# A change to a kernel

A Trainium2 kernel in Tile. Each change is traced through the code before it is run; then its result is given, and at the end why.

## The inputs

From the reference program:

~~~python
kernel_name = 'mk_flamingo_gated_d1_seqx_r2_ee6b0b'
~~~

The reference program's inputs, by name, type and shape:

~~~text
x: float32 [32, 100, 512]
ctx_1024: float32 [32, 722, 512]
mask_BxS2_bk1: bool [32, 722]
g_xattn: float32 [1]
g_ffn: float32 [1]
L0_xattn_W: float32 [512, 512]
L0_xattn_final_v: float32 [1, 512]
L0_ffn_clip_x: float32 [1]
L0_ffn_clip_down: float32 [1]
L0_ffn_w_gate: float32 [1408, 512]
L0_ffn_w_up: float32 [1408, 512]
L0_ffn_w_down: float32 [512, 1408]
~~~

## The kernel

This version passes the check below.

~~~python
import math
from contextlib import ExitStack
from functools import partial
import concourse.bass as bass
import concourse.tile as tile
from concourse import mybir
from concourse.masks import make_identity
from concourse._compat import with_exitstack
F32 = mybir.dt.float32
F32R = mybir.dt.float32r
BF16 = mybir.dt.bfloat16
I32 = mybir.dt.int32
U8 = mybir.dt.uint8
AF = mybir.ActivationFunctionType
ALU = mybir.AluOpType
AX = mybir.AxisListType
PSUM = bass.MemoryType.PSUM
P = 128
B, S, D = 32, 100, 512
S2 = 722
NL = 4
FF = 1408
NFC = D // P
NIC = FF // P
GB = 4
NG = B // GB
NP = B // 2
TB = GB * S
NT = B * S
NTT = NT // P
LN_EPS = 1e-5
QMAX = 127.0
MAGIC = 12582912.0
MASKED = -1e30
def _plan():
    order = [r for g in range(NG) for r in (g, B // 2 - 1 - g, B // 2 + g, B - 1 - g)]
    caps = []
    for r in order:
        u = (B - r) / (B + 1)
        c = S2 // 4 * (u + 0.75 * math.sqrt(u * (1.0 - u) / (B + 2))) + 1.0
        caps.append(min(S2 // 4, 2 * math.ceil(c / 2)))
    return order, caps
ORDER, CAPS = _plan()
NKG = [sum(CAPS[g * GB : (g + 1) * GB]) for g in range(NG)]
KMAX = max(CAPS)
NX = 16
def first_key(i):
    return sum(CAPS[i // GB * GB : i])
class Common:
    def __init__(self, nc, **kw):
        self.nc = nc
        self.__dict__.update(kw)
    def ln_stats(self, pool, src, mv, b):
        nc = self.nc
        st = pool.tile([S, nc.vector.BN_STATS_DIM], F32, tag="bnst", name=f"bnst{b}")
        nc.vector.bn_stats(st, src)
        nc.vector.bn_aggr(mv[:, b, :], st)
    def ln_rstd(self, mv, rstd, b0, n):
        nc, sl = self.nc, slice(b0, b0 + n)
        nc.gpsimd.tensor_scalar(rstd[:, sl], mv[:, sl, 1], LN_EPS, 1.0, ALU.add, ALU.mult)
        nc.gpsimd.tensor_tensor(rstd[:, sl], rstd[:, sl], self.nhalf[:, :n], ALU.pow)
    def ln_apply(self, dst, src, mv, rstd, b):
        self.nc.vector.tensor_scalar(dst, src, mv[:, b, 0:1], rstd[:, b : b + 1], ALU.subtract, ALU.mult)
    def weight_tile(self, pool, ps, src, row0, width, scale_col, dst):
        nc = self.nc
        pieces = [(c, min(D, width - c)) for c in range(0, width, D)]
        name = f"{dst.name}_{row0}"
        ws, wqs, inv = {}, {}, {}
        def load(k):
            c, n = pieces[k]
            ws[k] = pool.tile([P, n], F32, tag="wnat", bufs=4, name=f"wn_{name}_{c}")
            nc.sync.dma_start(out=ws[k], in_=src[row0 : row0 + P, c : c + n])
        def scale():
            big = pool.tile([P, len(pieces)], F32, tag="wbig", name=f"wb_{name}")
            for k in range(len(pieces)):
                nc.vector.tensor_reduce(big[:, k : k + 1], ws[k], AX.X, ALU.max, apply_absolute_value=True)
            if len(pieces) > 1:
                nc.vector.tensor_reduce(big[:, 0:1], big, AX.X, ALU.max)
            nc.vector.tensor_scalar_mul(scale_col, big[:, 0:1], 1.0 / QMAX)
            inv[0] = pool.tile([P, 1], F32, tag="winv", name=f"wi_{name}")
            nc.vector.reciprocal(inv[0], scale_col)
        def quantise(k):
            c, n = pieces[k]
            w = ws.pop(k)
            wqs[k] = pool.tile([P, n], BF16, tag="wq", bufs=4, name=f"wq_{name}_{c}")
            nc.gpsimd.tensor_scalar(w, w, inv[0], MAGIC, ALU.mult, ALU.add)
            nc.gpsimd.tensor_scalar(wqs[k], w, -MAGIC, 1.0, ALU.add, ALU.mult)
        def transpose(k):
            c0, m = pieces[k][0] // P, pieces[k][1] // P
            wq = wqs.pop(k)
            tp = ps.tile([P, m, P], BF16, tag="misc", name=f"wtp_{name}_{c0}")
            for c in range(m):
                nc.tensor.transpose(tp[:, c, :], wq[:, c * P : (c + 1) * P], self.identb)
            nc.scalar.copy(dst[:, c0 : c0 + m, row0 : row0 + P], tp)
        return load, scale, [(partial(quantise, k), partial(transpose, k)) for k in range(len(pieces))]
    def x2_prep(self, pool, ps, xn, i):
        nc = self.nc
        tp = ps.tile([P, NFC, S], F32, tag="misc", name=f"x2tp{i}")
        for c in range(NFC):
            nc.tensor.transpose(tp[:, c, :], xn[:, c * P : (c + 1) * P], self.ident[:S, :S])
        t = pool.tile([P, NFC * S], F32, tag="xs2", name=f"xs2_{i}")
        tp = tp.rearrange("p c s -> p (c s)")
        nc.scalar.copy(t, tp)
        nc.vector.tensor_reduce(self.amax[:, i : i + 1], tp, AX.X, ALU.max, apply_absolute_value=True)
        return lambda: nc.sync.dma_start(out=self.xn2_dram[bass.ds(self.batch(i), 1)].rearrange("o p n -> p (o n)"), in_=t)
    def weight_work(self):
        c = self
        work = [(c.w_gate, i * P, D, c.sg[:, i : i + 1], c.wgT) for i in range(NIC)]
        work += [(c.w_up, i * P, D, c.su[:, i : i + 1], c.wuT) for i in range(NIC)]
        work += [(c.w_down, i * P, FF, c.sd[:, i : i + 1], c.wdT) for i in range(NFC)]
        return work
def general_attention(tc, cm):
    nc = tc.nc
    KC = (S2 + P - 1) // P
    KLAST = S2 - (KC - 1) * P
    NFULL = (KC - 1) * P
    HALVES = ((0, 362), (362, 360))
    with ExitStack() as es:
        p2 = es.enter_context(tc.tile_pool(name="gp2", bufs=2))
        ps_k = es.enter_context(tc.tile_pool(name="gps_k", bufs=2, space=PSUM))
        ps_1 = es.enter_context(tc.tile_pool(name="gps_1", bufs=1, space=PSUM))
        wT = p2.tile([P, NFC, D], F32, name="wT", bufs=1)
        nc.sync.dma_start(out=wT, in_=cm.w_t.rearrange("(c p) h -> p c h", p=P))
        ctxT, vnat, msk, qT, kT, prob, pv, sums = ({} for _ in range(8))
        xr = cm.xr
        def load_x(g):
            for i in range(g * GB, (g + 1) * GB):
                cm.load_x(i)
        def load_ctx(b):
            v = cm.batch(b)
            c = p2.tile([P, S2 * NFC], F32, tag="ctxT", name=f"gctxT{b}")
            nc.sync.dma_start(out=c, in_=cm.ctx_t[bass.ds(v, 1)].rearrange("o p n -> p (o n)"))
            m = p2.tile([S, S2], U8, tag="mask", name=f"gmask{b}")
            nc.sync.dma_start(out=m, in_=cm.mask[bass.ds(v, 1), :].to_broadcast([S, S2]))
            t = p2.tile([P, KC, D], F32, tag="vnat", name=f"gvnat{b}")
            nc.sync.dma_start(out=t[:, : KC - 1, :],
                              in_=cm.ctx_nat[bass.ds(v, 1), :NFULL, :].rearrange("o (c p) d -> p (o c) d", p=P))
            nc.sync.dma_start(out=t[:KLAST, KC - 1, :],
                              in_=cm.ctx_nat[bass.ds(v, 1), NFULL:, :].rearrange("o p d -> p (o d)"))
            ctxT[b], msk[b], vnat[b] = c.rearrange("p (k c e) -> p k c e", c=NFC, e=2), m, t
        def ln1(g):
            for j in range(GB):
                cm.ln_stats(p2, xr[g * GB + j], cm.mv1, g * GB + j)
            cm.ln_rstd(cm.mv1, cm.rstd1, g * GB, GB)
        def ln2(g):
            cm.ln_rstd(cm.mv2, cm.rstd2, g * GB, GB)
            for j in range(GB):
                b = g * GB + j
                cm.ln_apply(xr[b], xr[b], cm.mv2, cm.rstd2, b)
                cm.x2_prep(p2, ps_1, xr[b], b)()
        def q_pair(pr):
            xnT = p2.tile([P, NFC, 2 * S], F32, tag="xnT", name=f"gxnT{pr}", bufs=1)
            for j in range(2):
                b = 2 * pr + j
                xn = p2.tile([S, D], F32, tag="xn", name=f"gxn{b}")
                cm.ln_apply(xn, xr[b], cm.mv1, cm.rstd1, b)
                tp = ps_1.tile([P, NFC, S], F32, tag="misc", name=f"gxtp{b}")
                for c in range(NFC):
                    nc.tensor.transpose(tp[:, c, :], xn[:, c * P : (c + 1) * P], cm.ident[:S, :S])
                nc.scalar.copy(xnT[:, :, j * S : (j + 1) * S], tp)
            q = p2.tile([P, NL, 2 * S], F32, tag="qT", name=f"gqT{pr}")
            for lp in range(NL // 2):
                qp = ps_1.tile([P, 2, 2 * S], F32, tag="misc", name=f"gqp{pr}_{lp}")
                for k in range(2):
                    l = 2 * lp + k
                    for c in range(NFC):
                        nc.tensor.matmul(qp[:, k, :], wT[:, c, l * P : (l + 1) * P], xnT[:, c, :],
                                         start=(c == 0), stop=(c == NFC - 1))
                for k in range(2):
                    l = 2 * lp + k
                    nc.vector.tensor_scalar(q[:, l, :], qp[:, k, :], 0.0, cm.fv[:, l : l + 1], ALU.max, ALU.mult)
            qT[pr] = q
        def k_proj(b, l):
            k = p2.tile([P, S2], F32, tag="kT", name=f"gkT{b}_{l}", bufs=3)
            for k0, n in HALVES:
                kp = ps_k.tile([P, n], F32, tag="kp", name=f"gkp{b}_{l}_{k0}")
                for c in range(NFC):
                    nc.tensor.matmul(kp, wT[:, c, l * P : (l + 1) * P],
                                     ctxT[b][:, k0 // 2 : (k0 + n) // 2, c, :],
                                     start=(c == 0), stop=(c == NFC - 1))
                if k0 == 0:
                    nc.scalar.activation(k[:, :n], kp, AF.Relu)
                else:
                    nc.vector.tensor_scalar_max(k[:, k0:], kp, 0.0)
            kT[b, l] = k
        def scores(b, l):
            k, pr = kT.pop((b, l)), b // 2
            sp = ps_1.tile([S, 2, 512], F32, tag="sc", name=f"gsc{b}_{l}")
            e = p2.tile([S, S2], F32, tag="prob", name=f"gprob{b}_{l}", bufs=3)
            for a, (k0, n) in enumerate(HALVES):
                nc.tensor.matmul(sp[:, a, :n], qT[pr][:, l, (b % 2) * S : (b % 2 + 1) * S], k[:, k0 : k0 + n],
                                 start=True, stop=True)
            for a, (k0, n) in enumerate(HALVES):
                nc.vector.scalar_tensor_tensor(e[:, k0 : k0 + n], msk[b][:, k0 : k0 + n], MASKED, sp[:, a, :n],
                                               ALU.mult, ALU.add)
            nmax = p2.tile([S, 1], F32, tag="nmax", name=f"gnmax{b}_{l}")
            nc.vector.tensor_reduce(nmax, e, AX.X, ALU.max, negate=True)
            if l == 0:
                sums[b] = p2.tile([S, NL], F32, tag="sums", name=f"gsums{b}")
            nc.scalar.activation(e, e, AF.Exp, bias=nmax, accum_out=sums[b][:, l : l + 1])
            prob[b, l] = e
        def prob_t(b, l):
            e = prob.pop((b, l))
            tp = ps_1.tile([P, 2, 512], F32, tag="pT", name=f"gpT{b}_{l}")
            eT = p2.tile([P, KC, S], F32, tag="eT", name=f"geT{b}_{l}")
            for c in range(KC - 1):
                nc.tensor.transpose(tp[:, 0, c * S : (c + 1) * S], e[:, c * P : (c + 1) * P], cm.ident[:S, :S])
            nc.tensor.transpose(tp[:KLAST, 1, :S], e[:, (KC - 1) * P :], cm.ident[:S, :S])
            nc.vector.tensor_copy(eT[:, : KC - 1, :].rearrange("p c s -> p (c s)"), tp[:, 0, : (KC - 1) * S])
            nc.scalar.copy(eT[:KLAST, KC - 1, :], tp[:KLAST, 1, :S])
            return eT
        def attend(b, l, eT):
            if l == 0:
                pv[b] = ps_1.tile([S, D], F32, tag="pv", name=f"gpv{b}")
            cols = slice(l * P, (l + 1) * P)
            for c in range(KC):
                kc = P if c < KC - 1 else KLAST
                nc.tensor.matmul(pv[b][:, cols], eT[:kc, c, :], vnat[b][:kc, c, cols],
                                 start=(c == 0), stop=(c == KC - 1))
            if l == NL - 1:
                r = p2.tile([S, NL], F32, tag="r", name=f"gr{b}")
                nc.vector.reciprocal(r, sums.pop(b))
                nc.vector.tensor_scalar_mul(r, r, cm.tanh_x[:S])
                for ll in range(NL):
                    cols = slice(ll * P, (ll + 1) * P)
                    nc.vector.scalar_tensor_tensor(xr[b][:, cols], pv[b][:, cols], r[:, ll : ll + 1], xr[b][:, cols],
                                                   ALU.mult, ALU.add)
                nc.sync.dma_start(out=cm.x2_dram[bass.ds(cm.batch(b), 1)].rearrange("o s d -> s (o d)"), in_=xr[b])
                cm.ln_stats(p2, xr[b], cm.mv2, b)
        weights = cm.weight_work()
        load_ctx(0)
        load_x(1)
        load_ctx(1)
        ln1(0)
        ln1(1)
        steps = [(b, l) for b in range(B) for l in range(NL)]
        n = len(steps)
        for i in range(n + 2):
            if i < n:
                b, l = steps[i]
                k_proj(b, l)
                if i == 0:
                    q_pair(0)
            eT = prob_t(*steps[i - 2]) if i >= 2 else None
            if 1 <= i <= n:
                scores(*steps[i - 1])
            if i >= 2:
                pb, pl = steps[i - 2]
                attend(pb, pl, eT)
                if pl == NL - 1:
                    if pb + 2 < B:
                        load_ctx(pb + 2)
                    if pb % GB == GB - 1:
                        g = pb // GB
                        ln2(g)
                        if g + 2 < NG:
                            load_x(g + 2)
                            ln1(g + 2)
            if i < n:
                if b % 2 == 1 and l == 1 and b // 2 + 1 < B // 2:
                    q_pair(b // 2 + 1)
                elif weights and b >= 2:
                    load, scale, parts = cm.weight_tile(p2, ps_1, *weights.pop(0))
                    for k in range(len(parts)):
                        load(k)
                    scale()
                    for part in parts:
                        for step in part:
                            step()
        assert not weights
def short_attention(tc, cm):
    nc = tc.nc
    with ExitStack() as es:
        p2 = es.enter_context(tc.tile_pool(name="w2", bufs=2))
        ps = es.enter_context(tc.tile_pool(name="wps", bufs=2, space=PSUM))
        nmask = p2.tile([B, KMAX], BF16, name="nmask", bufs=1)
        cH, cL, xn1, xT, qT, kT, val, prob, xn2, store, bias = ({} for _ in range(11))
        xr = cm.xr
        def load_ctx(g):
            for i in range(g * GB, (g + 1) * GB):
                cm.load_ctx(i)
        def load_v(i):
            v, val[i] = cm.batch(i), []
            for c in range(chunks(i)):
                t = p2.tile([P, D], F32, tag="v", name=f"v{i}_{c}", bufs=11)
                k0 = S2 - (chunks(i) - c) * P
                nc.sync.dma_start(out=t, in_=cm.ctx_nat[bass.ds(v, 1), k0 : k0 + P, :].rearrange("o p d -> p (o d)"))
                val[i].append(t)
        def chunks(i):
            return (CAPS[i] + P - 1) // P
        def split_ctx(g, each=False):
            cH[g] = p2.tile([P, NFC, NKG[g]], F32R, tag="cH", name=f"cH{g}", bufs=1)
            cL[g] = p2.tile([P, NFC, NKG[g]], F32R, tag="cL", name=f"cL{g}", bufs=1)
            pieces = [(first_key(i), CAPS[i]) for i in range(g * GB, (g + 1) * GB)] if each else [(0, NKG[g])]
            for k0, n in pieces:
                r = cm.raw[:, k0 * NFC : (k0 + n) * NFC].rearrange("p (k c e) -> p c k e", c=NFC, e=2)
                H, L = (t[g][:, :, k0 : k0 + n].rearrange("p c (k e) -> p c k e", e=2) for t in (cH, cL))
                nc.scalar.copy(H, r)
                nc.vector.tensor_tensor(L, r, H.bitcast(F32), ALU.subtract)
        def normalise(dst, src, mv, rstd, i):
            nb = p2.tile([S, 1], F32, tag="nb", name=f"nb_{dst.name}", bufs=3)
            nc.vector.scalar_tensor_tensor(nb, mv[:, i, 0:1], -1.0, rstd[:, i : i + 1], ALU.mult, ALU.mult)
            nc.scalar.activation(dst, src, AF.Identity, bias=nb, scale=rstd[:, i : i + 1])
        def ln1(i, n):
            for k in range(i, i + n):
                cm.ln_stats(p2, xr[k], cm.mv1, k)
            cm.ln_rstd(cm.mv1, cm.rstd1, i, n)
        def x_apply(i):
            xn1[i] = p2.tile([S, D], F32, tag="xn", name=f"xn{i}")
            normalise(xn1[i], xr[i], cm.mv1, cm.rstd1, i)
        def x_prep(i):
            g, j = i // GB, i % GB
            if j == 0:
                xT[g] = tuple(p2.tile([P, NFC, TB], F32R, tag=f"xT{n}", name=f"xT{n}{g}", bufs=1) for n in "HL")
            xn = xn1.pop(i)
            tp = ps.tile([P, NFC, S], F32, tag="misc", name=f"xtp{i}")
            for c in range(NFC):
                nc.tensor.transpose(tp[:, c, :], xn[:, c * P : (c + 1) * P], cm.ident[:S, :S])
            H, L = (t[:, :, j * S : (j + 1) * S] for t in xT[g])
            nc.scalar.copy(H, tp)
            nc.vector.tensor_tensor(L, tp, H.bitcast(F32), ALU.subtract)
        def project(dst, l, H, L):
            cols = slice(l * P, (l + 1) * P)
            terms = [(w, t, c) for w, t in ((cm.wH, H), (cm.wL, H), (cm.wH, L)) for c in range(NFC)]
            for n, (w, t, c) in enumerate(terms):
                nc.tensor.matmul(dst, w[:, c, cols], t[:, c, :], start=(n == 0), stop=(n == len(terms) - 1))
        def q_proj(g, l):
            if l == 0:
                qT[g] = p2.tile([P, NL, TB], F32, tag="qT", name=f"qT{g}")
            qp = ps.tile([P, TB], F32, tag="kp", name=f"qp{g}_{l}")
            project(qp, l, *xT[g])
            nc.vector.tensor_scalar(qT[g][:, l, :], qp, 0.0, cm.fv[:, l : l + 1], ALU.max, ALU.mult)
        def k_proj(g, l):
            if l == 0:
                kT[g] = p2.tile([P, NL, NKG[g]], F32, tag="kT", name=f"kT{g}")
            kp = ps.tile([P, NKG[g]], F32, tag="kp", name=f"kp{g}_{l}")
            project(kp, l, cH[g], cL[g])
            nc.scalar.activation(kT[g][:, l, :], kp, AF.Relu)
        units = [(i, h0, NL // chunks(i)) for i in range(B) for h0 in range(0, NL, NL // chunks(i))]
        of_group = [[n for n, u in enumerate(units) if u[0] // GB == g] for g in range(NG)]
        def scores(n):
            i, h0, nh = units[n]
            g, j, c = i // GB, i % GB, CAPS[i]
            w, k0 = chunks(i) * P, first_key(i)
            sp = ps.tile([S, nh, w], F32, tag="sc", name=f"sc{n}")
            nc.tensor.matmul(sp[:, :, :c], cm.pick[:, i : i + 1].to_broadcast([B, S]),
                             nmask[:, KMAX - c :].rearrange("b (o k) -> b o k", o=1).to_broadcast([B, nh, c]),
                             start=True, stop=False)
            for h in range(nh):
                nc.tensor.matmul(sp[:, h, :c], qT[g][:, h0 + h, j * S : (j + 1) * S], kT[g][:, h0 + h, k0 : k0 + c],
                                 start=False, stop=(h == nh - 1))
            e = p2.tile([S, nh, w], F32, tag="e", name=f"e{n}", bufs=3)
            if c < w:
                nc.gpsimd.memset(e[:, :, : w - c], 0.0)
            nmax = p2.tile([S, nh], F32, tag="nmax", name=f"nmax{n}")
            nc.vector.tensor_reduce(nmax, sp[:, :, :c], AX.X, ALU.max, negate=True)
            sums = p2.tile([S, nh], F32, tag="sums", name=f"sums{n}", bufs=3)
            for h in range(nh):
                nc.scalar.activation(e[:, h, w - c :], sp[:, h, :c], AF.Exp, bias=nmax[:, h : h + 1],
                                     accum_out=sums[:, h : h + 1])
            prob[n] = e, sums
        def prob_t(n):
            e, sums = prob[n]
            e = e.rearrange("s h k -> s (h k)")
            tp = ps.tile([P, 4, S], F32, tag="pT", name=f"pT{n}", bufs=1)
            for c in range(4):
                nc.tensor.transpose(tp[:, c, :], e[:, c * P : (c + 1) * P], cm.ident[:S, :S])
            eT = p2.tile([P, 4, S], F32, tag="eT", name=f"eT{n}")
            nc.scalar.copy(eT, tp)
            r = p2.tile([S, units[n][2], 1], F32, tag="r", name=f"r{n}")
            nc.vector.reciprocal(r[:, :, 0], sums)
            nc.vector.tensor_scalar_mul(r, r, cm.tanh_x[:S])
            prob[n] = eT, r
        def attend(n):
            i, h0, nh = units[n]
            eT, r = prob.pop(n)
            m = chunks(i)
            pv = ps.tile([S, nh, P], F32, tag="pv", name=f"pv{n}", bufs=1)
            for h in range(nh):
                cols = slice((h0 + h) * P, (h0 + h + 1) * P)
                for c in range(m):
                    nc.tensor.matmul(pv[:, h, :], eT[:, h * m + c, :], val[i][c][:, cols],
                                     start=(c == 0), stop=(c == m - 1))
            t = p2.tile([S, nh, P], F32, tag="av", name=f"av{n}")
            nc.vector.tensor_tensor(t, pv, r.to_broadcast([S, nh, P]), ALU.mult)
            xs = xr[i][:, h0 * P : (h0 + nh) * P]
            nc.gpsimd.tensor_tensor(xs, xs, t.rearrange("s h d -> s (h d)"), ALU.add)
        def ln2(i):
            cm.ln_stats(p2, xr[i], cm.mv2, i)
            cm.ln_rstd(cm.mv2, cm.rstd2, i, 1)
        def x2_apply(i):
            xn2[i] = p2.tile([S, D], F32, tag="xn2", name=f"xn2_{i}")
            normalise(xn2[i], xr[i], cm.mv2, cm.rstd2, i)
        def x2_prep(i):
            store[i] = cm.x2_prep(p2, ps, xn2.pop(i), i)
        def store_x2(i):
            nc.sync.dma_start(out=cm.x2_dram[bass.ds(cm.batch(i), 1)].rearrange("o s d -> s (o d)"), in_=xr[i])
        def store_xn2(i):
            store.pop(i)()
        ev = []
        def at(time, fn, *a):
            ev.append((time, len(ev), fn, a))
        nc.vector.tensor_scalar_mul(nmask, cm.mrow[:, S2 - KMAX :], MASKED)
        at(-2.0, split_ctx, 0, True)
        for g in range(NG):
            t0 = 8.0 * g
            for l in range(NL):
                at(t0 + (4.5 if g == 0 else 0.5) + l, q_proj, g, l)
                at(t0 + (0.5 if g == 0 else 4.5) + l, k_proj, g, l)
            for j in range(GB):
                i = g * GB + j
                at(t0 + 3.2 + 1.6 * j, load_v, i)
                if g > 0:
                    at(t0 - 11.8 + 2 * j, cm.load_x, i)
                if j % 2 == 0:
                    at(t0 - 6.0 + 1.5 * j, ln1, i, 2)
                at(t0 - 5.0 + j, x_apply, i)
                at(t0 - 3.9 + j, x_prep, i)
            if g > 0:
                at(t0 + 0.1, split_ctx, g)
                at(t0 - 6.0, load_ctx, g)
            nu = len(of_group[g])
            for k, n in enumerate(of_group[g]):
                t = t0 + 8.05 + 8.0 * k / nu
                at(t, scores, n)
                at(t + 1.4, prob_t, n)
                at(t + 2.4, attend, n)
                if k + 1 == nu or units[of_group[g][k + 1]][0] != units[n][0]:
                    i = units[n][0]
                    at(t + 3.3, ln2, i)
                    at(t + 4.0, x2_apply, i)
                    at(t + 4.9, x2_prep, i)
                    at(t + 4.4, store_x2, i)
                    at(t + 5.6, store_xn2, i)
        work = cm.weight_work()
        pieces = sum((w[2] + D - 1) // D for w in work)
        t = 1.0
        for w in work:
            load, scale, steps = cm.weight_tile(p2, ps, *w)
            dt = 57.0 / pieces
            for k in range(len(steps)):
                at(t + k * dt, load, k)
            last = t + (len(steps) - 1) * dt
            at(last + 1.2, scale)
            for k, (quantise, transpose) in enumerate(steps):
                at(last + 1.6 + k * dt, quantise)
                at(last + 3.4 + k * dt, transpose)
            t += len(steps) * dt
        for _, _, fn, a in sorted(ev, key=lambda e: e[:2]):
            fn(*a)
@with_exitstack
def gated_xattn_ffn(ctx: ExitStack, tc: tile.TileContext, x, ctx_nat, ctx_t, mask, plan, g_xattn, g_ffn,
                    w_t, final_v, clip_x, clip_down, w_gate, w_up, w_down, out):
    nc = tc.nc
    const = ctx.enter_context(tc.tile_pool(name="const", bufs=1))
    dram = ctx.enter_context(tc.tile_pool(name="dram", bufs=1, space=bass.MemoryType.DRAM))
    x2_dram = dram.tile([B, S, D], F32, name="x2d", tag="x2d")
    xn2_dram = dram.tile([B, P, NFC * S], F32, name="xn2d", tag="xn2d")
    es_w = ExitStack()
    wgu = es_w.enter_context(tc.tile_pool(name="wgu", bufs=1, side="right"))
    wgT = wgu.tile([P, NFC, FF], BF16, name="wgT")
    wuT = wgu.tile([P, NFC, FF], BF16, name="wuT")
    wdT = const.tile([P, NIC, D], BF16, name="wdT")
    sg = const.tile([P, NIC], F32, name="sg")
    su = const.tile([P, NIC], F32, name="su")
    sd = const.tile([P, NFC], F32, name="sd")
    es_a = ExitStack()
    apool = es_a.enter_context(tc.tile_pool(name="att", bufs=1, side="right"))
    mrow = apool.tile([B, S2], U8, name="mrow")
    nc.sync.dma_start(out=mrow, in_=mask)
    pl = const.tile([B, 2 * B + 2], F32, name="plan")
    nc.scalar.dma_start(out=pl, in_=plan)
    place, caps, index, tie = pl[:, :B], pl[0:1, B : 2 * B], pl[:, 2 * B : 2 * B + 1], pl[:, 2 * B + 1 :]
    es_s = ExitStack()
    start = es_s.enter_context(tc.tile_pool(name="start", bufs=1))
    wT = start.tile([P, NFC, D], F32, name="wT")
    for l in range(NL):
        nc.scalar.dma_start(out=wT[:, :, l * P : (l + 1) * P],
                            in_=w_t[:, l * P : (l + 1) * P].rearrange("(c p) h -> p c h", p=P))
    back = start.tile([B, S2], F32, name="back")
    nc.gpsimd.iota(back, [[-1, S2]], base=S2, channel_multiplier=0, allow_small_or_imprecise_dtypes=True)
    ident = const.tile([P, P], F32, name="ident")
    make_identity(nc, ident)
    ones = const.tile([P, P], F32, name="ones")
    nc.vector.memset(ones, 1.0)
    keys = apool.tile([B, 1], F32, name="keys")
    nc.vector.scalar_tensor_tensor(back, mrow, 0.0, back, ALU.is_equal, ALU.mult)
    nc.vector.tensor_reduce(keys, back, AX.X, ALU.max)
    skey = apool.tile([B, 1], F32, name="skey")
    nc.vector.tensor_scalar(skey, keys, float(B), tie, ALU.mult, ALU.add)
    diag = apool.tile([B, B], F32, name="diag")
    nc.vector.tensor_scalar_mul(diag, ident[:B, :B], skey)
    perm = const.tile([1, B], I32, name="perm")
    fits = apool.tile([1, B], F32, name="fits")
    flag = apool.tile([1, 1], I32, name="flag")
    pick = apool.tile([B, B], BF16, name="pick")
    with tc.tile_pool(name="ps_0", bufs=1, space=PSUM) as ps_0:
        krow = ps_0.tile([B, B], F32, name="krow")
        nc.tensor.matmul(krow, ones[:B, :B], diag, start=True, stop=True)
        nc.vector.tensor_scalar(diag, krow, skey, None, ALU.is_gt)
        rank = apool.tile([B, 1], F32, name="rank")
        nc.vector.tensor_reduce(rank, diag, AX.X, ALU.add)
        nc.vector.tensor_scalar(diag, place, rank, None, ALU.is_equal)
        row = ps_0.tile([1, 2, B], F32, name="row")
        nc.tensor.matmul(row[:, 0, :], index, diag, start=True, stop=True)
        nc.tensor.matmul(row[:, 1, :], keys, diag, start=True, stop=True)
        nc.vector.tensor_copy(perm, row[:, 0, :])
        nc.vector.tensor_tensor(fits, row[:, 1, :], caps, ALU.is_le)
        nc.vector.scalar_tensor_tensor(fits, row[:, 1, :], 1.0, fits, ALU.is_ge, ALU.mult)
        nc.vector.tensor_reduce(flag, fits, AX.X, ALU.min)
    nc.vector.tensor_copy(pick, diag)
    regs = {}
    def batch(i):
        if i not in regs:
            regs[i] = nc.values_load(perm[0:1, i : i + 1], engines=[mybir.EngineType.SP], min_val=0, max_val=B - 1,
                                     skip_runtime_bounds_check_because="a batch's index, by its rank")
        return regs[i]
    raw_ctx = apool.tile([P, max(NKG) * NFC], F32, name="raw_ctx")
    xtiles = [apool.tile([S, D], F32, name=f"x{n}") for n in range(NX)]
    xr = {i: xtiles[i % NX] for i in range(B)}
    def load_ctx(i):
        k0, n = first_key(i) * NFC, CAPS[i] * NFC
        nc.sync.dma_start(out=raw_ctx[:, k0 : k0 + n],
                          in_=ctx_t[bass.ds(batch(i), 1), :, S2 * NFC - n :].rearrange("o p n -> p (o n)"))
    def load_x(i):
        nc.sync.dma_start(out=xr[i], in_=x[bass.ds(batch(i), 1)].rearrange("o p d -> p (o d)"))
    for i in range(GB):
        load_ctx(i)
    for i in range(GB):
        load_x(i)
    wH = apool.tile([P, NFC, D], F32R, name="wH")
    wL = apool.tile([P, NFC, D], F32R, name="wL")
    for l in range(NL):
        cols = slice(l * P, (l + 1) * P)
        nc.scalar.copy(wH[:, :, cols], wT[:, :, cols])
        nc.vector.tensor_tensor(wL[:, :, cols], wT[:, :, cols], wH[:, :, cols].bitcast(F32), ALU.subtract)
    es_s.close()
    identb = const.tile([P, P], BF16, name="identb")
    nc.vector.tensor_copy(identb, ident)
    nmagic = const.tile([P, 1], F32, name="nmagic")
    nc.gpsimd.memset(nmagic, -MAGIC)
    pmagic = const.tile([P, 1], F32, name="pmagic")
    nc.gpsimd.memset(pmagic, MAGIC)
    nhalf = const.tile([S, GB], F32, name="nhalf")
    nc.gpsimd.memset(nhalf, -0.5)
    amax = const.tile([P, B], F32, name="amax")
    raw = const.tile([P, 4], F32, name="raw")
    for j, src in enumerate((g_xattn, g_ffn, clip_x, clip_down)):
        nc.gpsimd.dma_start(out=raw[:, j : j + 1], in_=src.rearrange("(o n) -> o n", o=1).to_broadcast([P, 1]))
    act = const.tile([P, 4], F32, name="act")
    nc.scalar.activation(act[:, 2:4], raw[:, 2:4], AF.Sigmoid)
    nc.scalar.activation(act[:, 0:2], raw[:, 0:2], AF.Tanh)
    tanh_x, tanh_f, sig_x, sig_d = (act[:, j : j + 1] for j in range(4))
    fv = const.tile([P, NL], F32, name="fv")
    nc.gpsimd.dma_start(out=fv, in_=final_v)
    mv1 = apool.tile([S, B, 2], F32, name="mv1")
    rstd1 = apool.tile([S, B], F32, name="rstd1")
    mv2 = apool.tile([S, B, 2], F32, name="mv2")
    rstd2 = apool.tile([S, B], F32, name="rstd2")
    cm = Common(nc, ident=ident, identb=identb, nhalf=nhalf, amax=amax, tanh_x=tanh_x, fv=fv, xr=xr, w_t=w_t, wH=wH, wL=wL,
                mv1=mv1, rstd1=rstd1, mv2=mv2, rstd2=rstd2, x2_dram=x2_dram, xn2_dram=xn2_dram,
                w_gate=w_gate, w_up=w_up, w_down=w_down, wgT=wgT, wuT=wuT, wdT=wdT, sg=sg, su=su, sd=sd,
                batch=batch, load_x=load_x, load_ctx=load_ctx, raw=raw_ctx, ctx_nat=ctx_nat, ctx_t=ctx_t, mask=mask, mrow=mrow, pick=pick)
    ok = nc.values_load(flag[0:1, 0:1], min_val=0, max_val=1,
                        skip_runtime_bounds_check_because="the least of zeros and ones")
    first = dict(regs)
    with tc.If(ok == 1, preferred_fallthrough_block=True) as cond:
        short_attention(tc, cm)
    with cond.Else():
        regs.clear()
        regs.update(first)
        general_attention(tc, cm)
    es_a.close()
    small = ctx.enter_context(tc.tile_pool(name="small", bufs=1))
    def global_scale(pool, ps, parts, sig, name):
        mx = pool.tile([P, 1], F32, name=f"mx_{name}")
        nc.vector.tensor_reduce(mx, parts, AX.X, ALU.max)
        row = ps.tile([1, P], F32, name=f"row_{name}", tag="gs", bufs=1)
        nc.tensor.transpose(row, mx, ident)
        gm = pool.tile([1, 1], F32, name=f"gm_{name}")
        nc.vector.tensor_reduce(gm, row, AX.X, ALU.max)
        col = ps.tile([P, 1], F32, name=f"col_{name}", tag="gs", bufs=1)
        nc.tensor.matmul(col, ones[0:1, :], gm, start=True, stop=True)
        sc = pool.tile([P, 1], F32, name=f"sc_{name}")
        nc.vector.tensor_scalar(sc, col, sig, 1.0 / QMAX, ALU.mult, ALU.mult)
        inv = pool.tile([P, 1], F32, name=f"inv_{name}")
        nc.vector.reciprocal(inv, sc)
        return sc, inv
    hpool = ctx.enter_context(tc.tile_pool(name="h", bufs=1))
    h = hpool.tile([P, NIC, NT], F32, name="h")
    hmax = small.tile([P, NG * NIC], F32, name="hmax")
    with tc.tile_pool(name="ffn", bufs=2) as fp, tc.tile_pool(name="ps_f", bufs=3, space=PSUM) as ps_f:
        xs, xq = {}, {}
        def load(g):
            xs[g] = fp.tile([P, GB, NFC, S], F32, name=f"xs{g}", tag="xs")
            nc.sync.dma_start(out=xs[g], in_=xn2_dram[g * GB : (g + 1) * GB].rearrange("j p (c s) -> p j c s", c=NFC))
        def quantise_x(g, parts):
            xq[g] = fp.tile([P, GB, NFC, S], BF16, name=f"xq{g}", tag="xq")
            n = NFC // parts
            for c in range(0, NFC, n):
                t, q = xs[g][:, :, c : c + n, :], xq[g][:, :, c : c + n, :]
                nc.scalar.activation(t, t, AF.Identity, bias=pmagic, scale=sx_inv)
                nc.vector.tensor_scalar(t, t, MAGIC + QMAX, MAGIC - QMAX - 1.0, ALU.min, ALU.max)
                if parts > 1:
                    nc.vector.tensor_scalar(q, t, MAGIC, None, ALU.subtract)
                else:
                    nc.gpsimd.tensor_scalar(q, t, -MAGIC, 1.0, ALU.add, ALU.mult)
        load(0)
        load(1)
        sx, sx_inv = global_scale(small, ps_f, amax, sig_x, "x")
        sgx = small.tile([P, NIC], F32, name="sgx")
        sux = small.tile([P, NIC], F32, name="sux")
        quantise_x(0, NFC)
        nc.vector.tensor_scalar_mul(sgx, sg, sx)
        nc.vector.tensor_scalar_mul(sux, su, sx)
        for g in range(NG):
            for i in range(NIC):
                gp = ps_f.tile([P, TB], F32, name=f"gp{g}_{i}", tag="gp")
                up = ps_f.tile([P, TB], F32, name=f"up{g}_{i}", tag="up")
                for dst, w in ((gp, wgT), (up, wuT)):
                    for c in range(NFC):
                        nc.tensor.matmul(dst, w[:, c, i * P : (i + 1) * P], xq[g][:, :, c, :],
                                         start=(c == 0), stop=(c == NFC - 1))
                hs = h[:, i, g * TB : (g + 1) * TB]
                sl = fp.tile([P, TB], F32, name=f"sl{g}_{i}", tag="sl")
                nc.scalar.activation(sl, gp, AF.Silu, scale=sgx[:, i : i + 1])
                nc.vector.scalar_tensor_tensor(hs, up, sux[:, i : i + 1], sl, ALU.mult, ALU.mult)
                nc.vector.tensor_reduce(hmax[:, g * NIC + i : g * NIC + i + 1], hs, AX.X, ALU.max,
                                        apply_absolute_value=True)
                if i == 2 and g + 1 < NG:
                    quantise_x(g + 1, 1)
                if i == 4 and g + 2 < NG:
                    load(g + 2)
    es_w.close()
    with tc.tile_pool(name="o", bufs=4) as op, tc.tile_pool(name="ps_o", bufs=4, space=PSUM) as ps_o:
        sdp = ps_o.tile([P, D], F32, name="sdp", tag="sdp", bufs=1)
        for c in range(NFC):
            dg = op.tile([P, P], F32, name=f"dg{c}", tag="dg")
            nc.gpsimd.tensor_scalar(dg, ident, sd[:, c : c + 1], 1.0, ALU.mult, ALU.mult)
            nc.tensor.matmul(sdp[:, c * P : (c + 1) * P], ones, dg, start=True, stop=True)
        sh, sh_inv = global_scale(small, ps_o, hmax, sig_d, "h")
        shf = small.tile([P, 1], F32, name="shf")
        oscale = small.tile([P, D], F32, name="oscale")
        x2 = {}
        def load2(t):
            x2[t] = op.tile([P, D], F32, name=f"x2_{t}", tag="x2")
            nc.sync.dma_start(out=x2[t], in_=x2_dram.rearrange("b s d -> (b s) d")[t * P : (t + 1) * P, :])
        for t in range(3):
            load2(t)
        for t in range(NTT):
            hs = h[:, :, t * P : (t + 1) * P]
            hq = op.tile([P, NIC, P], BF16, name=f"hq{t}", tag="hq", bufs=3)
            nc.vector.tensor_scalar(hs, hs, sh_inv, MAGIC, ALU.mult, ALU.add)
            nc.vector.tensor_scalar(hs, hs, MAGIC + QMAX, MAGIC - QMAX - 1.0, ALU.min, ALU.max)
            nc.scalar.activation(hq, hs, AF.Identity, bias=nmagic)
            if t == 0:
                nc.vector.tensor_scalar_mul(shf, sh, tanh_f)
                nc.vector.tensor_scalar_mul(oscale, sdp, shf)
            if t + 3 < NTT:
                load2(t + 3)
            o = ps_o.tile([P, D], F32, name=f"o{t}", tag="o", bufs=3)
            for i in range(NIC):
                nc.tensor.matmul(o, hq[:, i, :], wdT[:, i, :], start=(i == 0), stop=(i == NIC - 1))
            os = op.tile([P, D], F32, name=f"os{t}", tag="os")
            nc.vector.tensor_tensor(os, o, oscale, ALU.mult)
            nc.gpsimd.tensor_tensor(os, os, x2.pop(t), ALU.add)
            nc.sync.dma_start(out=out[t * P : (t + 1) * P, :], in_=os)
def kernel(**inputs):
    import numpy as np
    import concourse.bacc as bacc
    from concourse.bass_utils import run_bass_kernel_spmd
    a = {k: np.asarray(v) for k, v in inputs.items()}
    arrays = {
        "x": a["x"],
        "ctx_nat": a["ctx_1024"],
        "ctx_t": a["ctx_1024"].reshape(B, S2 // 2, 2, NFC, P).transpose(0, 4, 1, 3, 2).reshape(B, P, S2 * NFC),
        "mask": a["mask_BxS2_bk1"],
        "plan": np.stack([np.array(ORDER + CAPS + [b, B - 1 - b], np.float32) for b in range(B)]),
        "g_xattn": a["g_xattn"],
        "g_ffn": a["g_ffn"],
        "w_t": a["L0_xattn_W"].T,
        "final_v": a["L0_xattn_final_v"].reshape(NL, P).T,
        "clip_x": a["L0_ffn_clip_x"],
        "clip_down": a["L0_ffn_clip_down"],
        "w_gate": a["L0_ffn_w_gate"],
        "w_up": a["L0_ffn_w_up"],
        "w_down": a["L0_ffn_w_down"],
    }
    nc = bacc.Bacc("TRN2", target_bir_lowering=False, num_devices=1)
    feeds, args = {}, []
    for name, v in arrays.items():
        v = np.ascontiguousarray(v)
        feeds[f"in_{name}_dram"] = v
        args.append(nc.dram_tensor(f"in_{name}_dram", v.shape, mybir.dt.from_np(v.dtype), kind="ExternalInput").ap())
    args.append(nc.dram_tensor("out_0_dram", (NT, D), F32, kind="ExternalOutput").ap())
    with tile.TileContext(nc) as tc:
        gated_xattn_ffn(tc, *args)
    r = run_bass_kernel_spmd(nc, [feeds], core_ids=[0])
    return r.results[0]["out_0_dram"].reshape(B, S, D)
~~~

## The check

Each version is built for the chip and then run in the instruction-level simulator with its race detector on. The run must end, and the outputs must be finite and agree with the reference within bounds. A version can fail by a data race, a semaphore race, a deadlock, NaN or inf, wrong values, a read of memory that it has not written, or a refusal by the build. The simulator fills memory that was never written with NaN and refuses most reads of bytes that still belong to an earlier tile. Tile gives a tile its slot at its first write; tiles of one tag take their slots in the order in which the code first writes them, while other ready work may be reordered; a deadlock over slots is found when the kernel is built. The race detector takes semaphore waits and drains, with what follows from them, as order. Queue order serves between TensorE's matmuls and transposes, except in the row-tile case below; on another engine it does not order a compute instruction's write after an earlier compute instruction's read, whatever the distance. It also counts as data races, when nothing orders them, two engines on one PSUM bank and 32-partition quadrant, reads included; two matmuls from different row tiles of one tiling mode into one bank and quadrant; and two Pool instructions in which different Q7 cores both read or both write the same 16 partitions, the cores being counted from each operand's start partition. A wait on an engine's compute instruction covers its earlier compute instructions. Most reads of SBUF or PSUM bytes last written under another tensor's name are refused, padding included.

## Change 1, to the kernel above

~~~diff
--- before.py
+++ after.py
@@ -1,6 +1,8 @@
 import math
 from contextlib import ExitStack
 from functools import partial
+from heapq import heapify, heappop, heappush
+from types import GeneratorType
 import concourse.bass as bass
 import concourse.tile as tile
 from concourse import mybir
@@ -44,6 +46,27 @@
 NKG = [sum(CAPS[g * GB : (g + 1) * GB]) for g in range(NG)]
 KMAX = max(CAPS)
 NX = 16
+def run_events(events):
+    heap = list(events)
+    heapify(heap)
+    n = len(heap)
+    while heap:
+        time, _, fn = heappop(heap)
+        gen = fn()
+        if not isinstance(gen, GeneratorType):
+            continue
+        delay = next(gen, None)
+        if delay is not None:
+            heappush(heap, (time + delay, n, partial(resumed, gen)))
+            n += 1
+def resumed(gen):
+    return gen
+def finished(gen):
+    while True:
+        try:
+            next(gen)
+        except StopIteration as end:
+            return end.value
 def first_key(i):
     return sum(CAPS[i // GB * GB : i])
 class Common:
@@ -91,6 +114,7 @@
             tp = ps.tile([P, m, P], BF16, tag="misc", name=f"wtp_{name}_{c0}")
             for c in range(m):
                 nc.tensor.transpose(tp[:, c, :], wq[:, c * P : (c + 1) * P], self.identb)
+            yield 0.1
             nc.scalar.copy(dst[:, c0 : c0 + m, row0 : row0 + P], tp)
         return load, scale, [(partial(quantise, k), partial(transpose, k)) for k in range(len(pieces))]
     def x2_prep(self, pool, ps, xn, i):
@@ -100,6 +124,7 @@
             nc.tensor.transpose(tp[:, c, :], xn[:, c * P : (c + 1) * P], self.ident[:S, :S])
         t = pool.tile([P, NFC * S], F32, tag="xs2", name=f"xs2_{i}")
         tp = tp.rearrange("p c s -> p (c s)")
+        yield 0.1
         nc.scalar.copy(t, tp)
         nc.vector.tensor_reduce(self.amax[:, i : i + 1], tp, AX.X, ALU.max, apply_absolute_value=True)
         return lambda: nc.sync.dma_start(out=self.xn2_dram[bass.ds(self.batch(i), 1)].rearrange("o p n -> p (o n)"), in_=t)
@@ -147,7 +172,7 @@
             for j in range(GB):
                 b = g * GB + j
                 cm.ln_apply(xr[b], xr[b], cm.mv2, cm.rstd2, b)
-                cm.x2_prep(p2, ps_1, xr[b], b)()
+                finished(cm.x2_prep(p2, ps_1, xr[b], b))()
         def q_pair(pr):
             xnT = p2.tile([P, NFC, 2 * S], F32, tag="xnT", name=f"gxnT{pr}", bufs=1)
             for j in range(2):
@@ -264,9 +289,9 @@
                     for k in range(len(parts)):
                         load(k)
                     scale()
-                    for part in parts:
-                        for step in part:
-                            step()
+                    for quantise, transpose in parts:
+                        quantise()
+                        finished(transpose())
         assert not weights
 def short_attention(tc, cm):
     nc = tc.nc
@@ -296,18 +321,21 @@
                 r = cm.raw[:, k0 * NFC : (k0 + n) * NFC].rearrange("p (k c e) -> p c k e", c=NFC, e=2)
                 H, L = (t[g][:, :, k0 : k0 + n].rearrange("p c (k e) -> p c k e", e=2) for t in (cH, cL))
                 nc.scalar.copy(H, r)
+                yield 0.1 if each else 0.4
                 nc.vector.tensor_tensor(L, r, H.bitcast(F32), ALU.subtract)
         def normalise(dst, src, mv, rstd, i):
             nb = p2.tile([S, 1], F32, tag="nb", name=f"nb_{dst.name}", bufs=3)
             nc.vector.scalar_tensor_tensor(nb, mv[:, i, 0:1], -1.0, rstd[:, i : i + 1], ALU.mult, ALU.mult)
+            yield 0.05
             nc.scalar.activation(dst, src, AF.Identity, bias=nb, scale=rstd[:, i : i + 1])
         def ln1(i, n):
             for k in range(i, i + n):
                 cm.ln_stats(p2, xr[k], cm.mv1, k)
+                yield 0.2
             cm.ln_rstd(cm.mv1, cm.rstd1, i, n)
         def x_apply(i):
             xn1[i] = p2.tile([S, D], F32, tag="xn", name=f"xn{i}")
-            normalise(xn1[i], xr[i], cm.mv1, cm.rstd1, i)
+            yield from normalise(xn1[i], xr[i], cm.mv1, cm.rstd1, i)
         def x_prep(i):
             g, j = i // GB, i % GB
             if j == 0:
@@ -317,7 +345,9 @@
             for c in range(NFC):
                 nc.tensor.transpose(tp[:, c, :], xn[:, c * P : (c + 1) * P], cm.ident[:S, :S])
             H, L = (t[:, :, j * S : (j + 1) * S] for t in xT[g])
+            yield 0.12
             nc.scalar.copy(H, tp)
+            yield 0.12
             nc.vector.tensor_tensor(L, tp, H.bitcast(F32), ALU.subtract)
         def project(dst, l, H, L):
             cols = slice(l * P, (l + 1) * P)
@@ -329,12 +359,14 @@
                 qT[g] = p2.tile([P, NL, TB], F32, tag="qT", name=f"qT{g}")
             qp = ps.tile([P, TB], F32, tag="kp", name=f"qp{g}_{l}")
             project(qp, l, *xT[g])
+            yield 0.6
             nc.vector.tensor_scalar(qT[g][:, l, :], qp, 0.0, cm.fv[:, l : l + 1], ALU.max, ALU.mult)
         def k_proj(g, l):
             if l == 0:
                 kT[g] = p2.tile([P, NL, NKG[g]], F32, tag="kT", name=f"kT{g}")
             kp = ps.tile([P, NKG[g]], F32, tag="kp", name=f"kp{g}_{l}")
             project(kp, l, cH[g], cL[g])
+            yield 0.6
             nc.scalar.activation(kT[g][:, l, :], kp, AF.Relu)
         units = [(i, h0, NL // chunks(i)) for i in range(B) for h0 in range(0, NL, NL // chunks(i))]
         of_group = [[n for n, u in enumerate(units) if u[0] // GB == g] for g in range(NG)]
@@ -352,8 +384,10 @@
             e = p2.tile([S, nh, w], F32, tag="e", name=f"e{n}", bufs=3)
             if c < w:
                 nc.gpsimd.memset(e[:, :, : w - c], 0.0)
+            yield 0.25
             nmax = p2.tile([S, nh], F32, tag="nmax", name=f"nmax{n}")
             nc.vector.tensor_reduce(nmax, sp[:, :, :c], AX.X, ALU.max, negate=True)
+            yield 0.12
             sums = p2.tile([S, nh], F32, tag="sums", name=f"sums{n}", bufs=3)
             for h in range(nh):
                 nc.scalar.activation(e[:, h, w - c :], sp[:, h, :c], AF.Exp, bias=nmax[:, h : h + 1],
@@ -366,6 +400,7 @@
             for c in range(4):
                 nc.tensor.transpose(tp[:, c, :], e[:, c * P : (c + 1) * P], cm.ident[:S, :S])
             eT = p2.tile([P, 4, S], F32, tag="eT", name=f"eT{n}")
+            yield 0.1
             nc.scalar.copy(eT, tp)
             r = p2.tile([S, units[n][2], 1], F32, tag="r", name=f"r{n}")
             nc.vector.reciprocal(r[:, :, 0], sums)
@@ -381,29 +416,32 @@
                 for c in range(m):
                     nc.tensor.matmul(pv[:, h, :], eT[:, h * m + c, :], val[i][c][:, cols],
                                      start=(c == 0), stop=(c == m - 1))
+            yield 0.25
             t = p2.tile([S, nh, P], F32, tag="av", name=f"av{n}")
             nc.vector.tensor_tensor(t, pv, r.to_broadcast([S, nh, P]), ALU.mult)
+            yield 0.18
             xs = xr[i][:, h0 * P : (h0 + nh) * P]
             nc.gpsimd.tensor_tensor(xs, xs, t.rearrange("s h d -> s (h d)"), ALU.add)
         def ln2(i):
             cm.ln_stats(p2, xr[i], cm.mv2, i)
+            yield 0.2
             cm.ln_rstd(cm.mv2, cm.rstd2, i, 1)
         def x2_apply(i):
             xn2[i] = p2.tile([S, D], F32, tag="xn2", name=f"xn2_{i}")
-            normalise(xn2[i], xr[i], cm.mv2, cm.rstd2, i)
+            yield from normalise(xn2[i], xr[i], cm.mv2, cm.rstd2, i)
         def x2_prep(i):
-            store[i] = cm.x2_prep(p2, ps, xn2.pop(i), i)
+            store[i] = yield from cm.x2_prep(p2, ps, xn2.pop(i), i)
         def store_x2(i):
             nc.sync.dma_start(out=cm.x2_dram[bass.ds(cm.batch(i), 1)].rearrange("o s d -> s (o d)"), in_=xr[i])
         def store_xn2(i):
             store.pop(i)()
         ev = []
         def at(time, fn, *a):
-            ev.append((time, len(ev), fn, a))
+            ev.append((time, len(ev), partial(fn, *a)))
         nc.vector.tensor_scalar_mul(nmask, cm.mrow[:, S2 - KMAX :], MASKED)
         at(-2.0, split_ctx, 0, True)
         for g in range(NG):
-            t0 = 8.0 * g
+            t0 = 8.0 * g + (1.2 if g else 0.0)
             for l in range(NL):
                 at(t0 + (4.5 if g == 0 else 0.5) + l, q_proj, g, l)
                 at(t0 + (0.5 if g == 0 else 4.5) + l, k_proj, g, l)
@@ -413,9 +451,9 @@
                 if g > 0:
                     at(t0 - 11.8 + 2 * j, cm.load_x, i)
                 if j % 2 == 0:
-                    at(t0 - 6.0 + 1.5 * j, ln1, i, 2)
-                at(t0 - 5.0 + j, x_apply, i)
-                at(t0 - 3.9 + j, x_prep, i)
+                    at(t0 - 6.2 + 1.3 * j, ln1, i, 2)
+                at(t0 - (2.4 if g == 1 else 5.0) + (0.3 if g == 1 else 1) * j, x_apply, i)
+                at(t0 - (1.4 if g == 1 else 3.9) + (0.3 if g == 1 else 1) * j, x_prep, i)
             if g > 0:
                 at(t0 + 0.1, split_ctx, g)
                 at(t0 - 6.0, load_ctx, g)
@@ -446,8 +484,8 @@
                 at(last + 1.6 + k * dt, quantise)
                 at(last + 3.4 + k * dt, transpose)
             t += len(steps) * dt
-        for _, _, fn, a in sorted(ev, key=lambda e: e[:2]):
-            fn(*a)
+        with tc.manual_schedule():
+            run_events(ev)
 @with_exitstack
 def gated_xattn_ffn(ctx: ExitStack, tc: tile.TileContext, x, ctx_nat, ctx_t, mask, plan, g_xattn, g_ffn,
                     w_t, final_v, clip_x, clip_down, w_gate, w_up, w_down, out):
~~~

### Trace

1. The diff, hunk by hunk.
   - Imports, `run_events`, `resumed`, `finished`: a heap of (time, serial, fn) that resumes generators at time + delay.
   - `weight_tile.transpose` and `Common.x2_prep`: yield 0.1 between the TensorE transposes and the evacuation of PSUM tag `misc`.
   - General path: `finished(...)` drains both generators.
   - `split_ctx`: yield between the `cH` and `cL` writes.
   - `normalise`, `ln1`, `x_apply`: yields; tags `nb`, `xn`.
   - `x_prep`, `q_proj`, `k_proj`: yields before evacuating `misc` and `kp`.
   - `scores`, `prob_t`, `attend`, `ln2`, `x2_*`: yields; tags `sc`, `pT`, `pv`, `e`, `eT`, `av`.
   - Timetable: `t0` gains 1.2 for g > 0, `ln1` moves, and for g = 1 `x_apply` and `x_prep` get new offsets and spacing 0.3.
   - `tc.manual_schedule()` wraps the run.

2. Is the heap sound? Serials run 0..len-1 and continue from len, so a partial is never compared. `fn()` on a resumed entry returns the generator and `next` advances it. When a generator ends, the default None stops the requeueing. Plain functions such as `load_v` return None. In `x2_prep`, `yield from` carries the lambda, stored at t+5.0, and `store_xn2` pops it at t+5.6. `finished` returns `end.value`, the same lambda, for the general path. Python side closed.

3. Do producers still precede consumers? `ln1` for j=2 starts at t0-3.6, does stats at -3.6 and -3.4, and rstd at -3.2; `x_apply` for j=2 is at t0-3.0. In `scores`, `prob[n]` is set at t+0.37 and `prob_t` reads it at t+1.4; that leaves eT at t+1.5 and `attend` at t+2.4. `attend` adds into `xr` at t+2.83, before `ln2` at t+3.3, rstd at t+3.5 and `x2_apply` at t+4.0. Every consumer follows its producer.

4. Is any single-slot tag overrun? `xT` has bufs=1. For g=1, t0 = 9.2 and `x_prep(4)` runs at 7.8 with its copy at 7.92; the last reader of xT[0] is `q_proj(0,3)` at 7.5. For g=2, t0 = 17.2, the copy is at 13.42 and the last q_proj of g=1 is at 12.7. `cH` for g=1 is written at 9.3, while `k_proj(0,3)` was at 3.5; for g=2 it is written at 17.3 after 16.7. `pT` is emptied 0.1 later and `pv` 0.25 later, against units spaced at least 1.0 apart (at most 8 units in a group). All of these close.

5. `kp` has two slots and is evacuated after 0.6 with spacing 1.0. `sc` has two slots and is evacuated after 0.37. `e` has three slots, read at t+1.4 by the transposes. `xs2` is written at t+5.0 and stored at t+5.6, at least 1.0 per batch. In `x` reuse, `load_x` at t0-11.8 for j=0 follows the store of batch i-16, near t0-17.6 or earlier. Closed.

6. Does `xn` hold? Its tile call is `p2.tile([S, D], F32, tag="xn", name=f"xn{i}")` with no bufs, and `p2` was opened with `bufs=2`. For g=0, xn0 is written at -4.95 and xn1 at -3.95; x_prep(0) reads at -3.9, and xn2 is written at -2.95. At most two are live. For a middle group at spacing 1 the pattern is the same.

7. Group 1 uses `t0 - 2.4 + 0.3 * j` for `x_apply` and `t0 - 1.4 + 0.3 * j` for `x_prep`. With t0 = 9.2 the applies are at 6.8, 7.1, 7.4 and 7.7, and with the 0.05 yield the ScalarE writes come at 6.85, 7.15, 7.45 and 7.75. The preps, which hold the only readers of xn, are at 7.8, 8.1, 8.4 and 8.7. So xn4 and xn5 fill both slots, and xn6 is first written at 7.45, ahead of the transposes of xn4 at 7.8. All four tiles are written before the first is read.

8. Could separate engine queues still resolve this? Take each engine in emitted order, as `manual_schedule` by its name imposes. The xn6 activation on ScalarE waits for TensorE's transposes of xn4. TensorE can reach those if their `misc` slot is free, so this wait alone might clear. The xn7 activation at 7.75 needs xn5 freed by the transposes of `x_prep(5)` at 8.1. `misc` has two slots. Weight pieces number 11 + 11 + 4*3 = 34 and dt = 57/34 = 1.676, so weight transposes fall at 4.4, 6.08 and 7.753.

9. The `misc` users are then the third weight tile (7.753), xtp4 (7.8) and xtp5 (8.1). xtp5 needs one of the first two released. The weight tile is released by `nc.scalar.copy` at 7.853, and xtp4 needs `nc.scalar.copy(H, tp)` at 7.92. Both copies are on ScalarE behind xn7's activation at 7.75. In the emitted order that step 8 takes for each engine, neither copy can pass it. The cycle is xn7 -> transposes of xn5 -> `misc` slot -> ScalarE copy -> xn7.

10. Did the old version avoid this? It had spacing 1 with lag 1.1, and ready work could be reordered. The new spacing 0.3 with lag 1.0 needs four `xn` slots, and the fixed order removes the escape. The short branch is built whatever the mask holds, so data does not matter.

11. Weighing: the heap, the data dependencies and the other tags close. The `xn` tag in group 1 over-subscribes its two slots before any reader is emitted, and the cycle holds even with independent engine queues. The forecast is a slot deadlock found at build. The remaining doubt is whether `manual_schedule` keeps the emitted order strictly.

Verdict before the run: it deadlocks (chance of passing: 10 in 100).

### Result

The version deadlocked.

~~~text
DeadlockException: Deadlock detected!
Tile xtp5_543 (needed by I-544, InstMatmult from kernel.py::346) is waiting for a slot of tag 'misc' of pool 'wps' (bufs=2); all of that tag's slots are held by wtp_wgT_65_256_0_520, xtp4_527.
Tile xn7_514 (needed by I-519, InstActivation from kernel.py::330) is waiting for a slot of tag 'xn' of pool 'w2' (bufs=2); all of that tag's slots are held by xn5_480, xn6_490.
If the tiles on a line above must be live at the same time, raise bufs= for their tag or give some of them another tag.
  line 734, in kernel: with tile.TileContext(nc) as tc:
~~~

## Trying a fix

Steps 7 to 9 already found it. `xn7_514` waits while `xn5_480` and `xn6_490` hold `xn`; `xtp5_543` waits while `wtp_wgT_65_256_0_520` and `xtp4_527` hold `misc`. Applies must start late enough for two slots; moving them costs no SBUF, unlike raising `bufs`.

~~~diff
--- before.py
+++ after.py
@@ -453,5 +453,5 @@
                 if j % 2 == 0:
                     at(t0 - 6.2 + 1.3 * j, ln1, i, 2)
-                at(t0 - (2.4 if g == 1 else 5.0) + (0.3 if g == 1 else 1) * j, x_apply, i)
+                at(t0 - (1.9 if g == 1 else 5.0) + (0.3 if g == 1 else 1) * j, x_apply, i)
                 at(t0 - (1.4 if g == 1 else 3.9) + (0.3 if g == 1 else 1) * j, x_prep, i)
             if g > 0:
~~~

With t0 = 9.2 the xn writes come at 7.35, 7.65, 7.95 and 8.25, the transposes at 7.8, 8.1, 8.4 and 8.7. Thus xn6 follows the readers of xn4, and xn7 those of xn5. The weight copy at 7.853 frees `misc` before xtp5 at 8.1. No space is added, and xT is complete at 8.94, before `q_proj` at 9.7. A later slot cycle or the fixed order on SP remains the risk, a modest one. Chance of passing: 82 in 100.

The patched version passed the check.

The pass confirms that moving group 1's applies from `2.4` to `1.9` removes the deadlock, and that no later slot cycle stops the build; the patched version was not run on a chip. It cures the fault and keeps the rest of the change, giving up half a unit of the lead of each group 1 apply over its prep, 1.0 before and 0.5 now. Strict emission order stays an assumption. No other place needs mending.

## Why change 1 failed

A tile waits at its first write for a free slot of its tag, and the build refuses a cycle of such waits. The rule is in the check and the message; that ScalarE keeps the emitted order rests on reading `manual_schedule` by its name. Before the change, group 1 was spaced by 1 with a lag of 1.1, and ready work could be reordered.

On a chip. The build stops while the instructions are being ordered, so no program exists and nothing reaches a chip.

The trace in hindsight. The forecast before the first run was right, and by the right cause. The times of steps 7 to 9 recount correctly.

Step 10 is false in "needs four `xn` slots". As step 8 had seen, `xn6` can reuse the slot of `xn4`; by the same reasoning, with three slots `xn7` could take it (not run). The patched version passes with two, but at a lag of 0.5, so it does not test the count for a lag of 1.0.

Step 8 rested on a guess: "as `manual_schedule` by its name imposes". No printed line defines that call. The deadlock and the pass of the patched version fit strict order; they support the guess, but do not prove it, so the doubt left in step 11 is only reduced.

To carry over. When emission is retimed under `tc.manual_schedule()`, merge all events by time and, at each first write, check that a slot of that tag is free or that a release which frees one does not wait on this write or on work placed later on the same engine, directly or through other engines and other tags such as `misc`.
